# A change to a kernel

A Trainium2 kernel in Tile for eight cores. Each change is traced through the code before it is run; then its result is given, and at the end why.

## The inputs

The reference program's inputs, by name, type and shape, before any split over the cores:

~~~text
x: bfloat16 [4, 512, 64, 64]
L0_conv_wq: bfloat16 [128, 512]
L0_conv_bq: bfloat16 [128]
L0_conv_wk: bfloat16 [128, 512]
L0_conv_bk: bfloat16 [128]
L0_conv_wv: bfloat16 [128, 512]
L0_conv_bv: bfloat16 [128]
L0_conv_wo: bfloat16 [512, 128]
L0_conv_bo: bfloat16 [512]
L1_conv_W1: bfloat16 [128, 512]
L1_conv_s1: bfloat16 [128]
L1_conv_b1: bfloat16 [128]
L1_conv_Wr: bfloat16 [32, 128]
L1_conv_sr: bfloat16 [32]
L1_conv_br: bfloat16 [32]
L1_conv_Ws: bfloat16 [392, 32]
L1_conv_bs: bfloat16 [392]
L1_conv_W3: bfloat16 [512, 128]
L1_conv_s3: bfloat16 [512]
L1_conv_b3: bfloat16 [512]
~~~

## The kernel

This version passes the check below.

~~~python
import ml_dtypes
import numpy as np
import concourse.bass as bass
import concourse.tile as tile
from concourse import mybir
from concourse.libnrt import ArmIdentity, get_dma_mask_from_physical
BF = mybir.dt.bfloat16
F32 = mybir.dt.float32
ACT = mybir.ActivationFunctionType
ALU = mybir.AluOpType
ENG = mybir.EngineType
ALL = [list(range(8))]
PIECES = [[(0, 8)], [(29, 3), (8, 1)], [(25, 4), (9, 4)], [(13, 8)], [(21, 2)], [(23, 2)]]
SLOT = {}
for _p in PIECES:
    for _r0, _n in _p:
        for _r in range(_r0, _r0 + _n):
            SLOT[_r] = len(SLOT)
IN_SBUF = (2, 3, 4, 5, 6)
def input_shard_spec():
    return {"x": (("core_a", "core_b"), None, None, None)}
def kernel(tc, ins, outs):
    nc = tc.nc
    out = outs[0]
    by_logical = {a.logical: a.pa for a in (ArmIdentity(k, n=128) for k in range(128))}
    gm = np.zeros((128, 2), np.float32)
    gm[:, 0] = (np.arange(128) % 32) < 16
    gm[:, 1] = 1 - gm[:, 0]
    hm = np.zeros((2, 128, 2), np.float32)
    hm[0, :, 1] = 1.0
    hm[1, :, 0] = 1.0
    ident_d = nc.inline_tensor(np.eye(128).astype(ml_dtypes.bfloat16), name="ident_d")
    gm_d = nc.inline_tensor(gm, name="gm_d")
    hm_d = nc.inline_tensor(hm, name="hm_d")
    ctxs = []
    def enter(c):
        ctxs.append(c)
        return c.__enter__()
    sb = enter(tc.sbuf_pool(name="sb", bufs=1))
    wk = enter(tc.sbuf_pool(name="wk", bufs=2))
    pS = enter(tc.tile_pool(name="pS", bufs=3, space=bass.MemoryType.PSUM))
    pA = enter(tc.tile_pool(name="pA", bufs=1, space=bass.MemoryType.PSUM))
    pM = enter(tc.tile_pool(name="pM", bufs=3, space=bass.MemoryType.PSUM))
    dr = enter(tc.tile_pool(name="dr", bufs=1, space=bass.MemoryType.DRAM))
    lands = [sb.tile([128, 7, 1024], BF, name=f"land{c}") if c in IN_SBUF
             else dr.tile([7, 128, 1024], BF, name=f"land{c}") for c in range(8)]
    def land(u, q):
        return lands[u][:, q, :] if u in IN_SBUF else lands[u][q]
    K = [sb.tile([128, 2048], BF, name=f"K{i}") for i in range(2)]
    Vx = [sb.tile([128, 16, 129], BF, name=f"Vx{i}") for i in range(2)]
    ysend = sb.tile([128, 2, 192], BF, name="ysend")
    yrecv = sb.tile([128, 2, 192], BF, name="yrecv")
    yrecv2 = sb.tile([128, 2, 192], BF, name="yrecv2")
    mine = sb.tile([1, 8], BF, name="mine")
    every = sb.tile([1, 8, 8], BF, name="every")
    lands2 = [dr.tile([7, 128, 1024], BF, name=f"again{c}") for c in range(8)]
    cc = enter(tc.collective(replica_groups=ALL, shared_outs=[l[:] for l in lands] + [K[1][:], Vx[1][:], yrecv[:], yrecv2[:], every[:]] + [l[:] for l in lands2], sems=40))
    SK, SV, SY, SF, SY2, SU2 = cc.sems[34:40]
    WAVES = (((1, 2, 4), 16 * 2 + 8), ((3, 5, 6), 16 + 8 * 2), ((7,), 8))
    ONE = ((tuple(range(1, 8)), 16 * 3 + 8 * 4),)
    HALVED = ()
    arrive = {}
    free = list(cc.sems[:34])
    for u_ in range(8):
        arrive[u_, None] = [(ranks, n, free.pop(0)) for ranks, n in (WAVES if u_ >= 2 and u_ < 7 else ONE)]
        if u_ in HALVED:
            first, *later = arrive[u_, None]
            arrive[u_, 0] = [first]
            arrive[u_, 1] = [(*first[:2], free.pop(0)), *((ranks, 2 * n, sm) for ranks, n, sm in later)]
    hs = nc.sync.partition_id() % 2
    xin = ins["x"][0].rearrange("(t p) h w -> p t (h w)", p=128)
    ident = sb.tile([128, 128], BF, name="ident")
    def load(name, shape, src, eng=None):
        t = sb.tile(shape, BF, name=name)
        (eng or nc.scalar).dma_start(t[:], src)
        return t
    x_sb = sb.tile([128, 4, 2048], BF, name="x_sb")
    def load_x(r0, n):
        nc.sync.dma_start(x_sb[:, :, r0 * 64:(r0 + n) * 64], xin[:, :, bass.ds(hs * 2048 + r0 * 64, n * 64)])
    wk_n = load("wk_n", [128, 512], ins["L0_conv_wk"][:, :])
    nc.scalar.dma_start(ident[:], ident_d[:, :])
    load_x(0, 8)
    wq_n = load("wq_n", [128, 512], ins["L0_conv_wq"][:, :])
    wv_n = load("wv_n", [128, 512], ins["L0_conv_wv"][:, :])
    for r0 in (24, 8, 16):
        load_x(r0, 8)
    def vec(name, n, key, eng=None):
        if n <= 128:
            return load(name, [n, 1], ins[key].rearrange("(p o) -> p o", o=1), eng or nc.gpsimd)
        return load(name, [128, n // 128], ins[key].rearrange("(t p) -> p t", p=128), eng or nc.gpsimd)
    bk = vec("bk", 128, "L0_conv_bk")
    bvb = load("bvb", [128, 128], ins["L0_conv_bv"].rearrange("(o d) -> o d", o=1).broadcast_to([128, 128]), nc.gpsimd)
    bq = vec("bq", 128, "L0_conv_bq")
    w1_n = load("w1_n", [128, 512], ins["L1_conv_W1"][:, :], nc.sync)
    wo_n = load("wo_n", [128, 4, 128], ins["L0_conv_wo"].rearrange("(t p) d -> p t d", p=128), nc.sync)
    w3_n = load("w3_n", [128, 4, 128], ins["L1_conv_W3"].rearrange("(t p) d -> p t d", p=128), nc.sync)
    wr_n = load("wr_n", [32, 128], ins["L1_conv_Wr"][:, :], nc.gpsimd)
    ws_n = sb.tile([98, 4, 97], BF, name="ws_n")
    nc.gpsimd.memset(ws_n[:], 0.0)
    for o in (0, 64):
        nc.gpsimd.dma_start(ws_n[:, :, o:o + 32], ins["L1_conv_Ws"].rearrange("(t p) d -> p t d", p=98))
        nc.gpsimd.dma_start(ws_n[:, :, o + 32:o + 33], ins["L1_conv_bs"].rearrange("(t p o) -> p t o", p=98, o=1))
    s1 = vec("s1", 128, "L1_conv_s1", nc.scalar)
    b1 = vec("b1", 128, "L1_conv_b1", nc.scalar)
    sr = vec("sr", 32, "L1_conv_sr", nc.scalar)
    brr = sb.tile([97, 1], BF, name="brr")
    nc.gpsimd.memset(brr[:], 1.0)
    for o in (0, 64):
        nc.scalar.dma_start(brr[o:o + 32, :], ins["L1_conv_br"].rearrange("(p o) -> p o", o=1))
    bo = vec("bo", 512, "L0_conv_bo", nc.sync)
    s3 = vec("s3", 512, "L1_conv_s3", nc.sync)
    b3 = vec("b3", 512, "L1_conv_b3", nc.sync)
    gmask = sb.tile([128, 2], F32, name="gmask")
    nc.sync.dma_start(gmask[:], gm_d[:, :])
    hmask = sb.tile([128, 2], F32, name="hmask")
    nc.sync.dma_start(hmask[:], hm_d[bass.ds(hs, 1), :, :].rearrange("o p f -> (o p) f"))
    def f32c(name, t):
        o = sb.tile(list(t.shape), F32, name=name)
        nc.gpsimd.tensor_copy(o[:], t[:])
        return o
    def transp4(name, src_aps, width):
        n = len(src_aps)
        ps = pM.tile([128, 4, 128], BF, name="m")
        o = sb.tile([128, n, src_aps[0].shape[0]], BF, name=name)
        for i, a in enumerate(src_aps):
            nc.tensor.transpose(ps[:width, i, :a.shape[0]], a, ident[:a.shape[0], :a.shape[0]])
        nc.vector.tensor_copy(o[:width], ps[:width, :n, :src_aps[0].shape[0]])
        return o
    bk32 = f32c("bk32", bk)
    bq32 = f32c("bq32", bq)
    nc.gpsimd.memset(Vx[0][:, :, 128:129], 1.0)
    Q = sb.tile([128, 2048], BF, name="Q")
    zr = sb.tile([128, 16, 1], F32, name="zr")
    ones = sb.tile([128, 8], BF, name="ones")
    nc.gpsimd.memset(ones[:], 1.0)
    def proj(dst, wT, px, bias):
        ps = pM.tile([128, 512], F32, name="m")
        for t in range(4):
            nc.tensor.matmul(ps[:], wT[:, t, :], x_sb[:, t, px:px + 512], start=(t == 0), stop=(t == 3))
        nc.scalar.activation(dst[:, px:px + 512], ps[:], ACT.Identity, bias=bias[:, 0:1])
    def qproj(r0):
        ps = pM.tile([128, 512], F32, name="m")
        for t in range(4):
            nc.tensor.matmul(ps[:], wqT[:, t, :], x_sb[:, t, r0 * 64:r0 * 64 + 512], start=(t == 0), stop=(t == 3))
        i = 0
        while i < 8:
            n = 1
            while i + n < 8 and SLOT[r0 + i + n] == SLOT[r0 + i] + n:
                n += 1
            d = SLOT[r0 + i] * 64
            nc.scalar.activation(Q[:, d:d + n * 64], ps[:, i * 64:(i + n) * 64], ACT.Identity, bias=bq32[:, 0:1])
            i += n
    def vproj(px):
        ps = pM.tile([128, 4, 128], F32, name="m")
        for i in range(4):
            for t in range(4):
                nc.tensor.matmul(ps[:, i, :], x_sb[:, t, px + i * 128:px + (i + 1) * 128], wvT[:, t, :],
                                 start=(t == 0), stop=(t == 3))
        bv4 = bvb[:].rearrange("p (o d) -> p o d", o=1).broadcast_to([128, 4, 128])
        nc.vector.tensor_tensor(Vx[0][:, px // 128:px // 128 + 4, 0:128], ps[:], bv4, ALU.add)
    def to_sibling(dst, src, sem, n=16):
        for arm in tc.SwitchCoreId([ENG.Pool], n=128):
            t = by_logical[arm.logical ^ 1]
            m = get_dma_mask_from_physical(arm.pa.phys, t.phys)
            assert bin(m).count("1") == n
            cc.remote_dma(dst, src, remote_sem=sem, pid=t.pnc, routing_id=t.rid, dma_engine_mask=m)
        cc.wait_inc(sem, n, acquire=[dst])
    ms = tc.manual_schedule(engines={ENG.PE})
    ms.__enter__()
    zeros = sb.tile([128, 512], BF, name="zeros")
    nc.vector.memset(zeros[:], 0.0)
    def warm(n, w=512):
        ps = pS.tile([128, 512], F32, name="S")
        for _ in range(n):
            nc.tensor.matmul(ps[:, :w], zeros[:, 0:128], zeros[:, :w], start=True, stop=True)
    warm(8)
    transposed = {}
    for nm, w in (("wkT", wk_n), ("wqT", wq_n), ("wvT", wv_n)):
        transposed[nm] = transp4(nm, [w[:, i * 128:(i + 1) * 128] for i in range(4)], 128)
    wkT, wqT, wvT = transposed["wkT"], transposed["wqT"], transposed["wvT"]
    warm(3)
    proj(K[0], wkT, 0, bk32)
    qproj(0)
    proj(K[0], wkT, 24 * 64, bk32)
    vproj(0)
    proj(K[0], wkT, 8 * 64, bk32)
    vproj(24 * 64)
    proj(K[0], wkT, 16 * 64, bk32)
    to_sibling(K[1][:], K[0][:], SK)
    vproj(8 * 64)
    vproj(16 * 64)
    to_sibling(Vx[1][:], Vx[0][:], SV)
    w = {}
    w1s = sb.tile([128, 512], BF, name="w1s")
    w3s = sb.tile([128, 4, 128], BF, name="w3s")
    wrs = sb.tile([32, 128], BF, name="wrs")
    wrT = sb.tile([128, 97], BF, name="wrT")
    wowT = sb.tile([128, 128], BF, name="wowT")
    bias1 = sb.tile([128, 1], F32, name="bias1")
    bias_o = sb.tile([128, 4], F32, name="bias_o")
    wsp = sb.tile([97, 4, 192], BF, name="wsp")
    nc.gpsimd.memset(wrT[:], 0.0)
    nc.gpsimd.memset(wsp[:], 0.0)
    s1f, b1f, srf, s3f = (f32c(n, t) for n, t in (("s1f", s1), ("b1f", b1), ("srf", sr), ("s3f", s3)))
    brf = f32c("brf", brr)
    nc.vector.tensor_scalar(w1s[:], w1_n[:], s1f[:, 0:1], None, ALU.mult)
    for i in range(4):
        nc.vector.tensor_scalar(w3s[:, i, :], w3_n[:, i, :], s3f[:, i:i + 1], None, ALU.mult)
    nc.vector.tensor_scalar(wrs[:], wr_n[:], srf[:, 0:1], None, ALU.mult)
    nc.vector.tensor_tensor(bias_o[:], bo[:], b3[:], ALU.add)
    def w_a():
        w["w1sT"] = transp4("w1sT", [w1s[:, i * 128:(i + 1) * 128] for i in range(4)], 128)
    def w_b():
        w["woT"] = transp4("woT", [wo_n[:, i, :] for i in range(4)], 128)
    def w_c():
        w["w3sT"] = transp4("w3sT", [w3s[:, i, :] for i in range(4)], 128)
    def w_d():
        ps = pM.tile([128, 128], BF, name="m")
        nc.tensor.transpose(ps[:, 0:32], wrs[:], ident[:32, :32])
        for o in (0, 64):
            nc.vector.tensor_copy(wrT[:, o:o + 32], ps[:, 0:32])
    def w_e():
        ps = pM.tile([128, 512], F32, name="m")
        for t in range(4):
            nc.tensor.matmul(ps[:, 0:128], wo_n[:, t, :], w["w1sT"][:, t, :], start=(t == 0), stop=(t == 3))
        nc.vector.tensor_copy(wowT[:], ps[:, 0:128])
    def w_f():
        ps = pM.tile([128, 512], F32, name="m")
        for t in range(4):
            nc.tensor.matmul(ps[:, 0:1], w["w1sT"][:, t, :], bo[:, t:t + 1], start=(t == 0), stop=(t == 3))
        nc.vector.tensor_tensor(bias1[:], ps[:, 0:1], b1f[:], ALU.add)
    def w_g():
        ps = pM.tile([128, 4, 128], BF, name="m")
        for i in range(4):
            nc.tensor.transpose(ps[:97, i, :98], ws_n[:, i, :], ident[:98, :98])
        for g in range(8):
            p0 = 64 * (g // 4)
            nc.vector.tensor_copy(
                wsp[p0:p0 + 33, g % 4, 23:135].rearrange("p (i j) -> p i j", j=16)[:, :, 0:7],
                ps[p0:p0 + 33, g // 2, (g % 2) * 49:(g % 2) * 49 + 49].rearrange("p (i j) -> p i j", i=7))
    def w_q(r0):
        return lambda: qproj(r0)
    WEIGHTS = [w_q(24), w_q(8), w_a, w_b, w_e, w_f, w_c, w_q(16), w_d, w_g]
    ypad = sb.tile([128, 38, 72], BF, name="ypad")
    nc.gpsimd.memset(ypad[:], 0.0)
    Y2 = sb.tile([128, 8, 38, 16], BF, name="Y2")
    O = sb.tile([128, 2048], BF, name="O")
    LAG = 3
    pend = []
    norm = {}
    def steps(pi):
        runs = PIECES[pi]
        n = sum(nr for _, nr in runs) * 64
        q = Q[:, SLOT[runs[0][0]] * 64:SLOT[runs[0][0]] * 64 + n]
        nq = n // 128
        per = 512 // n
        accs = []
        def step(k0):
            S = pS.tile([128, per, n], F32, name="S")
            kb = K[k0 // 16]
            for k in range(per):
                kk = (k0 + k) % 16
                nc.tensor.matmul(S[:, k, :], kb[:, kk * 128:(kk + 1) * 128], q, start=True, stop=True)
            P = wk.tile([128, per, n], BF, name="P", bufs=5)
            nc.scalar.activation(P[:], S[:], ACT.Exp)
            def av():
                if k0 == 0:
                    accs.extend(pA.tile([128, 2, 256], F32, name=f"acc{i}") for i in range((nq + 1) // 2))
                for k in range(per):
                    kt = k0 + k
                    for i in range(nq):
                        nc.tensor.matmul(accs[i // 2][:, i % 2, 0:129], P[:, k, i * 128:(i + 1) * 128], Vx[kt // 16][:, kt % 16, :],
                                         start=(kt == 0 and i % 2 == 0), stop=(kt == 31), skip_group_check=True)
                if k0 + per == 32:
                    ons = []
                    for h in range((nq + 1) // 2):
                        m = min(2, nq - 2 * h)
                        i0 = SLOT[runs[0][0]] // 2 + 2 * h
                        rz = zr[:, i0:i0 + m, :]
                        nc.vector.reciprocal(rz, accs[h][:, :m, 128:129])
                        for i in range(m):
                            on = wk.tile([128, 128], BF, name="on", bufs=8)
                            if h:
                                nc.scalar.activation(on[:], accs[h][:, i, 0:128], ACT.Copy, scale=zr[:, i0 + i, :])
                            else:
                                nc.vector.tensor_scalar(on[:], accs[h][:, i, 0:128], zr[:, i0 + i, :], None, ALU.mult)
                            ons.append(on)
                    norm[pi] = ons
            pend.append(av)
            if len(pend) > LAG:
                pend.pop(0)()
        return [lambda k0=k0: step(k0) for k0 in range(0, 32, per)]
    def drain():
        while pend:
            pend.pop(0)()
    def o_q(pi):
        def f():
            ps = pM.tile([128, 512], BF, name="m")
            for i, on in enumerate(norm[pi]):
                nc.tensor.transpose(ps[:, i * 128:(i + 1) * 128], on[:], ident[:])
            o = 0
            for r0, nr in PIECES[pi]:
                nc.vector.tensor_copy(O[:, r0 * 64:(r0 + nr) * 64], ps[:, o * 64:(o + nr) * 64])
                o += nr
        return f
    def spread(p0, p1):
        for o in range(2):
            src = ypad[:, p0:p1, 8 * o:8 * o + 64].rearrange("p r (t w) -> p t r w", w=16)
            dst = Y2[:, :, p0:p1, :].rearrange("p (t o) r w -> p o t r w", o=2)[:, o]
            nc.vector.tensor_copy(dst, src)
    def y_q(r0, nr, after=None):
        px, n = r0 * 64, nr * 64
        st = {}
        def f0():
            st["ps"] = ps = pM.tile([128, 512], F32, name="m")
            for t in range(4):
                nc.tensor.matmul(ps[:, :n], w["w1sT"][:, t, :], x_sb[:, t, px:px + n], start=(t == 0), stop=False)
        def f1():
            ps = st["ps"]
            nc.tensor.matmul(ps[:, :n], wowT[:], O[:, px:px + n], start=False, stop=True)
            nc.vector.tensor_scalar(ypad[:, 3 + r0:3 + r0 + nr, 3:67], ps[:, :n].rearrange("p (r w) -> p r w", w=64),
                                    bias1[:, 0:1], 0.0, ALU.add, ALU.max)
            spread(3 + r0, 3 + r0 + nr)
            if after:
                after()
        return [f0, f1]
    bands = {}
    band_tiles = {}
    def band_q(parts, tail=False):
        nt = sum(nr for _, nr in parts) * 4
        if parts[0] not in band_tiles:
            band_tiles[parts[0]] = (sb.tile([97, 16, nt], BF, name=f"tt{parts[0][0]}"),
                                    sb.tile([128, 8, 16, nt], BF, name=f"band{parts[0][0]}"))
        tt, band = band_tiles[parts[0]]
        t0 = 0
        res = []
        for r0, nr in parts:
            def f(r0=r0, nr=nr, t0=t0):
                nb = nr // 2
                n = nr * 64
                ps = pM.tile([128, 512], F32, name="m")
                nc.tensor.matmul(ps[:97, :n], wrT[:], ypad[:, 3 + r0:3 + r0 + nr, 3:67], start=True, stop=True)
                for ra in range(2):
                    src = ps[:97, :n].rearrange("p (b a t w) -> p a b t w", b=nb, a=2, t=8)[:, ra]
                    dst = tt[:, ra * 8:(ra + 1) * 8, t0:t0 + nb * 8].rearrange("p w (b t) -> p b t w", b=nb)
                    nc.vector.tensor_scalar(dst, src, brf[:, 0:1], 0.0, ALU.add, ALU.max)
            res.append(f)
            for b in range(nr // 2):
                bands[r0 // 2 + b] = (band, t0 + b * 8)
            t0 += nr * 4
        na = 16 if nt <= 32 else 8
        for p in range(4):
            for a0 in range(0, 16, na):
                def g(p=p, a0=a0):
                    shape = [128, na, nt]
                    if tail == 2 and p % 2:
                        pss = [pS.tile(shape, F32, name="S") for _ in range(2)]
                    else:
                        pss = [pM.tile(shape, F32, name="m"),
                               pA.tile(shape, F32, name="acc1") if tail else pM.tile(shape, F32, name="m")]
                    for a in range(na):
                        s = 23 - ((a0 + a) // 8) * 16 - (a0 + a) % 8
                        for qd in range(2):
                            nc.tensor.matmul(pss[qd][:, a, :], wsp[64 * qd:64 * qd + 33, p, s:s + 128],
                                             tt[64 * qd:64 * qd + 33, a0 + a, :], start=True, stop=True, tile_position=(64 * qd, 0))
                    nc.vector.tensor_copy(band[:, p, a0:a0 + na, :], pss[0][:])
                    nc.scalar.copy(band[:, 4 + p, a0:a0 + na, :], pss[1][:])
                res.append(g)
        return res
    def out_view(q, u):
        b, h = q // 2, q % 2
        return out[b].rearrange("(t p) (e r) w -> e p t (r w)", p=128, e=16)[h * 8 + u]
    def unit_q(u, tail=False, send_to=None):
        st = {}
        def window(r):
            rb = 2 * u + r
            pool, name = (pS, "S") if u == 5 and r == 0 else (pM, "m")
            ps = pool.tile([128, 8, 128], BF, name=name)
            for t in range(8):
                nc.tensor.transpose(ps[:, t, :], Y2[:, t, 2 * rb:2 * rb + 8, :].rearrange("p r w -> p (r w)"), ident[:])
            st[r] = yw = wk.tile([128, 8, 128], BF, name="yw", bufs=4)
            if tail and r:
                nc.scalar.copy(yw[:], ps[:])
            else:
                nc.vector.tensor_copy(yw[:], ps[:])
        def main(r):
            if r == 0:
                st["ps"] = pM.tile([128, 2, 256], F32, name="m")
            ps = st["ps"]
            band, t0 = bands[2 * u + r]
            for t in range(8):
                for j in range(4):
                    o = ps[32 * j:32 * j + 32, :, r * 128:(r + 1) * 128].rearrange(
                        "p g (a w) -> p g a w", a=2)[:, :, :, 8 * t:8 * t + 8]
                    nc.tensor.matmul(o, st[r][:, t, 32 * j:32 * j + 32],
                                     band[:, 2 * j:2 * j + 2, :, t0 + t].rearrange("p g a -> p (g a)"),
                                     start=True, stop=True, tile_position=(0, 32 * j))
            if r == 1:
                st["inv"] = inv = wk.tile([128, 256], BF, name="inv", bufs=3)
                tmp = wk.tile([128, 256], F32, name="tmp")
                if tail:
                    nc.scalar.activation(tmp[:], ps[:, 0, :], ACT.Copy, scale=gmask[:, 0:1])
                else:
                    nc.vector.tensor_scalar(tmp[:], ps[:, 0, :], gmask[:, 0:1], None, ALU.mult)
                nc.vector.scalar_tensor_tensor(inv[:], ps[:, 1, :], gmask[:, 1:2], tmp[:], ALU.mult, ALU.add)
        def attn_proj(oh):
            px = u * 256
            pool, name = ((pA, "acc0"), (pS, "S"))[oh] if tail and u < 6 else ((pM, "m"), (pS, "S"))[oh] if tail else (pM, "m")
            st[2 + oh] = ps = pool.tile([128, 2, 256], F32, name=name)
            for o in range(2):
                ob = 2 * oh + o
                nc.tensor.matmul(ps[:, o, :], w["woT"][:, ob, :], O[:, px:px + 256], start=(o == 0), stop=False,
                                 skip_group_check=True)
                if tail and not o:
                    nc.tensor.matmul(ps[:, o, :], ident[:], x_sb[:, ob, px:px + 256], start=False, stop=False,
                                     skip_group_check=True)
        halved = tail and u in HALVED
        def inv_proj(oh):
            px = u * 256
            if halved:
                st["osb"] = osb = wk.tile([128, 2, 256], BF, name=f"osb{oh}", bufs=3)
            elif oh == 0:
                st["osb"] = osb = wk.tile([128, 4, 256], BF, name="osb", bufs=3)
            else:
                osb = st["osb"]
            ps = st[2 + oh]
            for o in range(2):
                ob = 2 * oh + o
                nc.tensor.matmul(ps[:, o, :], w["w3sT"][:, ob, :], st["inv"][:], start=False, stop=True, skip_group_check=True)
            for o in range(2):
                ob = 2 * oh + o
                dst = osb[:, o if halved else ob, :]
                if tail and not o:
                    nc.scalar.activation(dst, ps[:, o, :], ACT.Identity, bias=bias_o[:, ob:ob + 1])
                else:
                    nc.vector.scalar_tensor_tensor(dst, ps[:, o, :], bias_o[:, ob:ob + 1], x_sb[:, ob, px:px + 256],
                                                   ALU.add, ALU.add)
            if halved:
                send(osb, oh)
            elif oh == 1:
                (send_to or send)(osb)
        def send(osb, half=None):
            c = slice(0, 4) if half is None else slice(2 * half, 2 * half + 2)
            for arm in tc.SwitchCoreId([ENG.Pool, ENG.SP], n=128):
                r = arm.logical % 8
                if r == 0:
                    nc.sync.dma_start(out=out_view(0, u)[:, c, :], in_=osb[:])
                    for qs, n, sem in arrive[u, half]:
                        d = c if 1 in qs else slice(0, 4)
                        cc.wait_inc(sem, n, acquire=[land(u, q - 1)[:, d.start * 256:d.stop * 256] for q in qs])
                        for q in qs:
                            nc.sync.dma_start(out=out_view(q, u)[:, d, :],
                                              in_=land(u, q - 1).rearrange("p (t n) -> p t n", t=4)[:, d, :])
                else:
                    t = by_logical[arm.logical - r]
                    m = get_dma_mask_from_physical(arm.pa.phys, t.phys)
                    sem = next(sm for ranks, _, sm in arrive[u, half] + arrive[u, None] if r in ranks)
                    cc.remote_dma(land(u, r - 1)[:, c.start * 256:c.stop * 256], osb[:], remote_sem=sem, pid=t.pnc,
                                  routing_id=t.rid, dma_engine_mask=m)
        def both(f):
            def g():
                f(0)
                f(1)
            return g
        if tail:
            fin = [both(attn_proj), both(inv_proj)]
        else:
            fin = [lambda: (attn_proj(0), inv_proj(0)), lambda: (attn_proj(1), inv_proj(1))]
        return [lambda: window(0), lambda: window(1), lambda: main(0), lambda: main(1), *fin]
    def send_top():
        nc.vector.tensor_copy(ysend[:, 0, :].rearrange("p (r w) -> p r w", w=64), ypad[:, 3:6, 3:67])
    def send_bottom():
        nc.vector.tensor_copy(ysend[:, 1, :].rearrange("p (r w) -> p r w", w=64), ypad[:, 32:35, 3:67])
        to_sibling(yrecv[:], ysend[:], SY)
    def halo(yrecv=yrecv):
        for i, p0 in ((1, 0), (0, 35)):
            nc.vector.tensor_scalar(ypad[:, p0:p0 + 3, 3:67], yrecv[:, i, :].rearrange("p (r w) -> p r w", w=64),
                                    hmask[:, 1 - i:2 - i], None, ALU.mult)
            spread(p0, p0 + 3)
    def keep():
        warm(1)
    def weave(pi, pre, fill):
        att = steps(pi)
        done = 0
        lead = LAG if pi else 0
        for i, a in enumerate(att):
            if pi and i == LAG:
                for f in pre:
                    f()
            a()
            want = len(fill) * (i + 1 - lead) // max(1, len(att) - lead) if i >= lead else 0
            while done < want:
                fill[done]()
                done += 1
    def send_halo():
        nc.vector.tensor_copy(ysend[:, 0, :].rearrange("p (r w) -> p r w", w=64), ypad[:, 3:6, 3:67])
        nc.vector.tensor_copy(ysend[:, 1, :].rearrange("p (r w) -> p r w", w=64), ypad[:, 32:35, 3:67])
        to_sibling(yrecv[:], ysend[:], SY)
    y = {r0: y_q(r0, n, send_halo if r0 == 29 else None)
         for r0, n in ((0, 8), (29, 3), (8, 1), (25, 4), (9, 4), (13, 8), (21, 2), (23, 2))}
    b0 = band_q([(0, 8), (26, 6), (8, 2)])
    b2 = band_q([(10, 8), (18, 2)], True)
    b4 = band_q([(20, 6)], 2)
    U = {u: unit_q(u, u >= 4) for u in range(8)}
    def none():
        pass
    weave(0, [], WEIGHTS[:6])
    weave(1, WEIGHTS[6:], [y[0][0], o_q(0), y[0][1]])
    weave(2, [y[29][0], y[8][0]], [none, none, o_q(1), none, y[29][1], y[8][1], b0[0], none, none, none, none, none, none, none, halo, none])
    weave(3, [y[25][0], y[9][0]],
          [o_q(2), none, y[25][1], y[9][1], U[0][0], *b0[1:4], U[0][1], *b0[4:], *U[0][2:], *U[7], *U[1][:4]])
    ms.__exit__(None, None, None)
    ms = tc.manual_schedule(engines={ENG.PE, ENG.Activation, ENG.DVE})
    ms.__enter__()
    weave(4, [*U[1][4:], y[13][0]],
          [o_q(3), keep, y[13][1], keep, b2[0], b2[1], keep, *b2[2:], *U[2]])
    weave(5, [*U[3][:2], y[21][0]],
          [o_q(4), U[3][2], y[21][1], U[3][3], U[4][0], U[3][4], U[4][1], U[3][5], U[4][2], U[4][3]])
    drain()
    okb = sb.tile([128, 1], BF, name="okb")
    def check_rows():
        ok = wk.tile([128, 16], F32, name="ok")
        z = zr[:].rearrange("p a o -> p (a o)")
        nc.vector.tensor_scalar(ok[:], z, 1e-30, None, ALU.is_gt)
        nc.vector.scalar_tensor_tensor(ok[:], z, 1e20, ok[:], ALU.is_lt, ALU.mult)
        with nc.allow_low_precision("0 or 1"):
            nc.vector.tensor_reduce(okb[:], ok[:], mybir.AxisListType.X, ALU.min)
    def check():
        ps = pM.tile([128, 512], F32, name="m")
        nc.tensor.matmul(ps[:1, 0:8], okb[:], ones[:], start=True, stop=True)
        nc.vector.tensor_scalar(mine[:], ps[:1, 0:8], 127.5, None, ALU.is_lt)
        cc.remote_dma_broadcast_einops(every[:], mine[:], remote_sem=SF, repeat="R p f -> S p R f")
    tailq = [y[23][0], U[4][4], o_q(5), keep, U[4][5], y[23][1], keep, keep, b4[0], U[5][0], keep, b4[1], b4[2], U[5][4],
             b4[3], U[5][1], b4[4], check_rows, U[5][2], U[6][0], U[5][3], U[6][1], U[5][5], U[6][2], U[6][3], U[6][4],
             keep, check, U[6][5]]
    for f in tailq:
        f()
    ms.__exit__(None, None, None)
    any_bad = wk.tile([1, 1], F32, name="any_bad")
    bad_i = wk.tile([1, 1], mybir.dt.int32, name="bad_i")
    cc.wait_inc(SF, 16, acquire=[every[:]])
    nc.vector.tensor_reduce(any_bad[:], every[:].rearrange("p r f -> p (r f)"), mybir.AxisListType.X, ALU.max)
    nc.vector.tensor_copy(bad_i[:], any_bad[:])
    bad = nc.values_load(bad_i[0:1, 0:1], engines=(ENG.PE, ENG.Activation, ENG.DVE, ENG.Pool), min_val=0, max_val=1)
    row_of = {v: k for k, v in SLOT.items()}
    def attention_max(i):
        q = Q[:, i * 128:(i + 1) * 128]
        mx = wk.tile([128, 8], F32, name="mx")
        nm = wk.tile([128, 1], F32, name="nm")
        def scores(c):
            S = pS.tile([128, 512], F32, name="S")
            nc.tensor.matmul(S[:], q, K[c // 4][:, (c % 4) * 512:(c % 4) * 512 + 512], start=True, stop=True)
            return S
        for c in range(8):
            S = scores(c)
            nc.vector.tensor_reduce(mx[:, c:c + 1], S[:], mybir.AxisListType.X, ALU.max)
        nc.vector.tensor_reduce(nm[:], mx[:], mybir.AxisListType.X, ALU.max)
        nc.vector.tensor_scalar(nm[:], nm[:], -1.0, None, ALU.mult)
        acc = pA.tile([128, 2, 256], F32, name="acc0")
        for c in range(8):
            S = scores(c)
            P = wk.tile([128, 512], BF, name="P", bufs=5)
            nc.scalar.activation(P[:], S[:], ACT.Exp, bias=nm[:, 0:1])
            pt = pM.tile([128, 4, 128], BF, name="m")
            for k in range(4):
                nc.tensor.transpose(pt[:, k, :], P[:, k * 128:(k + 1) * 128], ident[:])
            PT = wk.tile([128, 4, 128], BF, name="P", bufs=5)
            nc.vector.tensor_copy(PT[:], pt[:])
            for k in range(4):
                kt = 4 * c + k
                nc.tensor.matmul(acc[:, 0, 0:129], PT[:, k, :], Vx[kt // 16][:, kt % 16, :], start=(kt == 0), stop=(kt == 31))
        nc.vector.reciprocal(zr[:, i, :], acc[:, 0, 128:129])
        on = wk.tile([128, 128], BF, name="on", bufs=8)
        nc.vector.tensor_scalar(on[:], acc[:, 0, 0:128], zr[:, i, :], None, ALU.mult)
        po = pM.tile([128, 128], BF, name="m")
        nc.tensor.transpose(po[:], on[:], ident[:])
        for k in range(2):
            r = row_of[2 * i + k]
            nc.vector.tensor_copy(O[:, r * 64:r * 64 + 64], po[:, k * 64:k * 64 + 64])
    with tc.If(bad != 0, preferred_fallthrough_block=False):
        for i in range(16):
            attention_max(i)
        for r0 in range(0, 32, 8):
            for f in y_q(r0, 8):
                f()
        nc.vector.tensor_copy(ysend[:, 0, :].rearrange("p (r w) -> p r w", w=64), ypad[:, 3:6, 3:67])
        nc.vector.tensor_copy(ysend[:, 1, :].rearrange("p (r w) -> p r w", w=64), ypad[:, 32:35, 3:67])
        to_sibling(yrecv2[:], ysend[:], SY2)
        halo(yrecv2)
        for parts in ([(0, 8), (26, 6), (8, 2)], [(10, 8), (18, 2)], [(20, 6)]):
            for f in band_q(parts):
                f()
        for u in range(8):
            def send2(osb, u=u):
                for arm in tc.SwitchCoreId([ENG.Pool], n=128):
                    r = arm.logical % 8
                    if r == 0:
                        nc.gpsimd.dma_start(out=out_view(0, u), in_=osb[:])
                    else:
                        t = by_logical[arm.logical - r]
                        m = get_dma_mask_from_physical(arm.pa.phys, t.phys)
                        cc.remote_dma(lands2[u][r - 1], osb[:], remote_sem=SU2, pid=t.pnc, routing_id=t.rid, dma_engine_mask=m)
            for f in unit_q(u, False, send2):
                f()
        for arm in tc.SwitchCoreId([ENG.Pool], n=128):
            if arm.logical % 8 == 0:
                cc.wait_inc(SU2, 8 * (16 * 3 + 8 * 4), acquire=[l[:] for l in lands2])
                for u in range(8):
                    for q in range(1, 8):
                        nc.gpsimd.dma_start(out=out_view(q, u), in_=lands2[u][q - 1].rearrange("p (t n) -> p t n", t=4))
    for c in reversed(ctxs):
        c.__exit__(None, None, None)
~~~

## The check

Each version is built for the chip and then run in the instruction-level simulator with its race detector on. The run must end, and the outputs must be finite and agree with the reference within bounds. A version can fail by a data race, a semaphore race, a deadlock, NaN or inf, wrong values, a read of memory that it has not written, or a refusal by the build. The simulator fills memory that was never written with NaN and refuses most reads of bytes that still belong to an earlier tile. Tile gives a tile its slot at its first write; tiles of one tag take their slots in the order in which the code first writes them, while other ready work may be reordered; a deadlock over slots is found when the kernel is built.

## Change 1, to the kernel above

~~~diff
--- before.py
+++ after.py
@@ -513,9 +513,10 @@
     ms = tc.manual_schedule(engines={ENG.PE, ENG.Activation, ENG.DVE})
     ms.__enter__()
     weave(4, [*U[1][4:], y[13][0]],
-          [o_q(3), keep, y[13][1], keep, b2[0], b2[1], keep, *b2[2:], *U[2]])
-    weave(5, [*U[3][:2], y[21][0]],
-          [o_q(4), U[3][2], y[21][1], U[3][3], U[4][0], U[3][4], U[4][1], U[3][5], U[4][2], U[4][3]])
+          [o_q(3), U[2][0], keep, y[13][1], U[2][2], keep, b2[0], b2[1], U[2][1], b2[2], b2[3], U[2][3], keep, b2[4], U[2][4], b2[5],
+           U[2][5], keep, b2[6], U[3][0], b2[7], U[3][1], b2[8], keep, b2[9]])
+    weave(5, [keep, U[3][2], U[3][3], y[21][0]],
+          [o_q(4), U[4][0], U[3][4], y[21][1], U[3][5], none, U[4][2], U[4][1], none, U[4][3]])
     drain()
     okb = sb.tile([128, 1], BF, name="okb")
     def check_rows():
@@ -530,8 +531,8 @@
         nc.tensor.matmul(ps[:1, 0:8], okb[:], ones[:], start=True, stop=True)
         nc.vector.tensor_scalar(mine[:], ps[:1, 0:8], 127.5, None, ALU.is_lt)
         cc.remote_dma_broadcast_einops(every[:], mine[:], remote_sem=SF, repeat="R p f -> S p R f")
-    tailq = [y[23][0], U[4][4], o_q(5), keep, U[4][5], y[23][1], keep, keep, b4[0], U[5][0], keep, b4[1], b4[2], U[5][4],
-             b4[3], U[5][1], b4[4], check_rows, U[5][2], U[6][0], U[5][3], U[6][1], U[5][5], U[6][2], U[6][3], U[6][4],
+    tailq = [y[23][0], U[4][4], o_q(5), keep, y[23][1], U[4][5], keep, b4[0], U[5][0], keep, b4[1], b4[2], U[5][4],
+             b4[3], U[5][1], b4[4], keep, check_rows, U[5][2], U[6][0], U[5][3], U[6][1], U[5][5], U[6][2], U[6][3], U[6][4],
              keep, check, U[6][5]]
     for f in tailq:
         f()
~~~

### Trace

1. The hunks.
   - `weave(4, …)`: U[2]'s six parts, formerly after all of `b2`, now run among them, and `U[3][0]`, `U[3][1]` move in from the next weave. Touched, among others: tags "m", "S", "acc1", "yw", "inv", tiles `Y2`, `tt10`, `band10`.
   - `weave(5, …)`: the pre list becomes `keep, U[3][2], U[3][3], y[21][0]`; U[3] and U[4] parts shift in the fill.
   - `tailq`: `y[23][1]` precedes `U[4][5]`, and one `keep` moves to just before `check_rows`.

2. Names. `unit_q` returns `[window 0, window 1, main 0, main 1, fin0, fin1]`. `b2 = band_q([(10, 8), (18, 2)], True)` has nt = (8+2)*4 = 40, so `na` = 8. It holds 2 projections plus 4*2 = 8 g's: indices 0 to 9. `b2[9]` exists.

3. Does `U[2][0]` read `Y2` rows not yet spread? rb = 4 reads padded rows 8..15, image rows 5..12. `y[0]` gives 0..7, `y[8]` gives 8, `y[9]` gives 9..12, all in earlier weaves. `U[2][1]` has rb = 5, image rows 7..14; row 13 on comes from `y[13][1]`, which stands before it. Both are covered.

4. Which band tiles do the mains read? `bands[r0 // 2 + b]` gives band0 the entries 0..3, 13..15 and 4, and band10 the entries 5..8 and 9. `U[2][2]` is `main(0)` and takes `bands[4]`, in band0; `*b0[4:]` finished in weave 3. This one is safe.

5. `U[2][3]` is `main(1)`: `band, t0 = bands[2 * u + r]` is `bands[5]`, that is band10 at t0 = 0. For j = 0..3 it reads `band[:, 2 * j:2 * j + 2, :, t0 + t]`: groups 0..7, all 16 values of a.
   - `b2[2]` (p=0, a0=0) writes `band[:, 0, 0:8]` and `band[:, 4, 0:8]`.
   - `b2[3]` (p=0, a0=8) writes a = 8..15 of the same two groups.
   - `b2[4]` is p=1, a0=0; `b2[8]` and `b2[9]` are p=3.

   The new fill is `U[2][1], b2[2], b2[3], U[2][3], keep, b2[4]`. At the first matmul of `main(1)` (t=0, j=0), group 1 is an operand and no instruction has written it. Groups 2, 3, 5, 6 and 7 are also absent.

6. Could anything fill those groups earlier, or could scheduling turn the order round? `band_tiles` makes one tile named `band10`; no memset touches it, and only g writes it. The writes from `b2[4]` on follow the read in the code, so the dependency is write-after-read and keeps them behind it. PE is also in `manual_schedule`. The tile already holds its slot from `b2[2]`, but the missing columns are bare memory; `sb` has `bufs=1` and this name occurs once. The read therefore meets bytes never written.

7. Consequence: the moving operand for j=0 mixes good group 0 with NaN fill in group 1. Were that read let through, the sums would go to `ps`, then `inv`, `osb`, and through `send` to core 0. The fault is inherent in the order, with no race needed.

8. Is a slot cycle met first? `main(0)` of U[2] holds one "m" bank until `main(1)`'s reads. Meanwhile `b2[0]`, `b2[1]`, `U[2][1]`, `b2[2]` and `b2[3]` take "m" in turn. Three slots less one leaves two, each released by its own copy; with slots taken from a free pool no cycle follows. A strictly rotating allocator would stall here, but the printed lines do not show one. "yw" has four buffers: U[2]'s pair plus at most U[3]'s pair fits.

9. The rest. "acc1" from `b2` comes after piece 3's accumulators finish, since three pending steps run before index `LAG`; piece 4 has nq = 1 and uses only "acc0". `U[3]` reads `bands[6]` and `bands[7]` in weave 5, after `b2[9]`. Its window 1 (rb = 7) needs image rows 11..18, present. `U[4][1]` has rb = 9, image rows 15..22; row 22 comes from `y[21][1]`, which precedes it. `U[4][2]` and `U[4][3]` use `bands[8]` and `bands[9]`, complete. In `tailq`, `U[4][5]` and `y[23][1]` share no data.

10. Ranking: the read in step 5 is certain on every schedule and hits fresh SBUF. The slot question in step 8 is only possible. The forecast is a failure on a read of never-written memory at U[2]'s `main(1)`, with NaN in the output as its alternate face.

Verdict before the run: it reads memory that it has not written, or goes out of bounds (chance of passing: 4 in 100).

### Result

The version read memory that it had not written, or went out of bounds.

~~~text
concourse.bass_interp.WorkerFailure: Worker process crashed during simulation: 1 (exit code 1), 2 (exit code 1), 3 (exit code 1), 5 (exit code 1), 6 (exit code 1), 7 (exit code 1), 8 (exit code 1)
Worker 1 raised RuntimeError: Attempt to read data for sbuf tensor band10_637 (id: 70) accessed memory that's partially uninitialized
(The other workers' errors are in this exception's `raised`, and on stderr.)
~~~

## Trying a fix

Step 5 found this fault: the partly uninitialized `band10_637` is `band10`, read by `U[2][3]` while `b2[4]` to `b2[9]` are unwritten. The repair must place `U[2][3]` after `b2[9]`; `U[2][4]` and `U[2][5]` follow, since they need its `inv`.

~~~diff
--- before.py
+++ after.py
@@ -514,6 +514,6 @@
     ms.__enter__()
     weave(4, [*U[1][4:], y[13][0]],
-          [o_q(3), U[2][0], keep, y[13][1], U[2][2], keep, b2[0], b2[1], U[2][1], b2[2], b2[3], U[2][3], keep, b2[4], U[2][4], b2[5],
-           U[2][5], keep, b2[6], U[3][0], b2[7], U[3][1], b2[8], keep, b2[9]])
+          [o_q(3), U[2][0], keep, y[13][1], U[2][2], keep, b2[0], b2[1], U[2][1], b2[2], b2[3], keep, b2[4], b2[5],
+           keep, b2[6], U[3][0], b2[7], U[3][1], b2[8], keep, b2[9], U[2][3], U[2][4], U[2][5]])
     weave(5, [keep, U[3][2], U[3][3], y[21][0]],
           [o_q(4), U[4][0], U[3][4], y[21][1], U[3][5], none, U[4][2], U[4][1], none, U[4][3]])
~~~

All eight groups of `band10` are written before `main(1)` reads them. The new risk is that `main(0)` holds one of three "m" banks for longer. The failing version already placed five "m" tiles inside that hold and got through the build, so the two free banks should serve the rest. Four "yw" buffers hold both pairs of U[2] and U[3]. The later U[3], U[4] and tail orders meet their bands and rows. Chance of passing: 90 in 100.

The patched version passed the check.

The run confirms the new order as a whole: all ten `b2` steps precede `U[2][3]`, and the "m" slots suffice; nothing was run on a chip. The patch cures the fault and adds no needless wait, since `U[2][3]` needs `b2[9]`. It gives up running `U[2][3]`, `U[2][4]` and `U[2][5]` among the `b2` steps. The other hunks passed only together with it.

## Why change 1 failed

The rule is that every byte a matmul reads must already have been written by a step before it in the code. It comes from `main(r)`: for j = 0..3 it takes groups 0 to 7, while each filler g writes only `p` and `4 + p`. Before the change, `*b2[2:], *U[2]` protected these lines. On a chip the bare groups would come from leftover SBUF bytes and give wrong rows for unit 2.

The trace in hindsight. Steps 2, 5 and 6 decided the case and hold. Step 1 is inexact: `U[2][0]` and `U[2][2]` run before `b2[0]`, not among the steps of `b2`. The forecast does not rest on that.

Step 8's slot doubt rested on a guess about a rotating allocator. The failing version reached simulation, so its build found no such cycle. The patched version opens its "m" bank at `U[2][2]` and keeps it across all of `b2` and three windows until `U[2][3]`, and it built and passed.

To carry over. When a reordering puts a consumer among the steps that fill its tile, list which groups each step writes and check that every group the consumer reads is written by steps before it in the code.
